# A change to a kernel

A Trainium2 kernel in raw Bass for eight cores. Each change is traced through the code before it is run; then its result is given, and at the end why.

## The inputs

From the reference program:

~~~python
kernel_name = 'mk_prb_d2_jaxref_r8_24f289'
~~~

The reference program's inputs, by name, type and shape, before any split over the cores:

~~~text
L0_attn_x: float32 [16, 512, 128]
L0_attn_Q: float32 [64, 128, 16]
L0_attn_K: float32 [64, 128, 16]
L0_attn_V: float32 [64, 128, 16]
L0_attn_W: float32 [128, 64, 16]
L0_ffn_w_gate: int32 [384, 128]
L0_ffn_w_up: int32 [384, 128]
L0_ffn_w_down: int32 [128, 384]
L1_attn_Wq: float32 [128, 128]
L1_attn_Wv: float32 [128, 128]
L1_attn_Wo: float32 [128, 128]
L1_attn_bo: float32 [128]
L1_ffn_router_w: float32 [8, 128]
L1_ffn_w_gate: float32 [8, 256, 128]
L1_ffn_w_up: float32 [8, 256, 128]
L1_ffn_w_down: float32 [8, 128, 256]
~~~

## The kernel

This version passes the check below. Parts that the changes do not touch are left out, as marked.

~~~python
from contextlib import ExitStack
import numpy as np
import concourse.bass as bass
from concourse import mybir
F32 = mybir.dt.float32
F16 = mybir.dt.float16
BF16 = mybir.dt.bfloat16
I32 = mybir.dt.int32
ALU = mybir.AluOpType
ACT = mybir.ActivationFunctionType
AX_X = mybir.AxisListType.X
P = 128
CORES = 8
ALL_BATCH, SEQ, D = 16, 512, 128
BATCH = ALL_BATCH // CORES
NB = SEQ // P
NT = BATCH * NB
H = 16
DQ = 64
NPAIR = H // 2
UNITS = BATCH * NPAIR
# ... lines 22 to 25 left out
DH = D // H
STRIP = 32
NG = H * STRIP // P
GH = P // STRIP
MAXIMA = NB * GH
GROUPS = BATCH * NG
ROT_BASE = 10000.0
EPS = 1e-5
ROOT_BITS = 0x5F3759DF
INT_SCALE = float(np.float32(1.0 / 127.0))
QK_SCALE = float(np.float32((DQ / D) ** 0.5 / DQ ** 0.5))
OUT_SCALE = 1.0 / H
ROT_SCALE = float(np.float32(DH ** -0.5))
# ... lines 39 to 45 stand in the diff
    emb = np.concatenate([freqs, freqs], axis=-1)
    cos, sin = np.cos(emb), np.sin(emb)
    sign = np.where(np.arange(DH) < DH // 2, -1.0, 1.0).astype(np.float32)
    sin_signed = sin * sign
    k = cos + sin_signed
    k_hi = k.astype(np.float16)
    k_lo = (k - k_hi.astype(np.float32)).astype(np.float16)
    keys = np.zeros((P, GH, 2, SEQ), np.float16)
# ... lines 54 to 62 left out
def wait(eng, sem, value):
    if value > 0:
        eng.wait_ge(sem, value)
class Core:
    pass
def build(nc, dram, out):
    c = Core()
    c.dram, c.out = dram, out
    with ExitStack() as ctx:
# ... lines 72 to 74 left out
        c.xT = [sb("xT_hi", [P, BATCH * SEQ], F16), sb("xT_lo", [P, BATCH * SEQ], F16)]
        c.ident = sb("ident", [P, P])
# ... lines 77 to 95 left out
        psum = ctx.enter_context(nc.psum_tensor("psum", [P, 8 * 512], F32))
        c.banks = lambda first, n=1: psum[:, first * 512:(first + n) * 512]
# ... lines 98 to 104 left out
        c.norm0 = Norm(nc, c, ctx, "norm0", (5, 7))
        c.norm1 = Norm(nc, c, ctx, "norm1", (7, 0), newton=4)
        c.ffn0 = Gated(nc, c, ctx, "ffn0", 1, c.ffn, c.ffn_down, NHID, gate=(2, 3, 5), up=(0, 4, 2), out=(1,),
                       first_batch=1)
        c.experts = Gated(nc, c, ctx, "moe", E, c.moe, c.moe_down, NFH, gate=(6, 2), up=(7, 3), out=(4, 5),
                          last_out=(0, 1, 5, 6))
        with ExitStack() as layer0:
# ... lines 112 to 116 left out
            c.weights = Weights(nc, c, ctx, layer0)
# ... lines 118 to 121 left out
def warm_up(nc, c, pe, count):
    for _ in range(count):
        pe.matmul(c.banks(2)[:, 0:P], c.identb[:, :], c.identb[:, :], start=True, stop=True)
def program(nc, c):
    w, norm0, at0, ffn, at1, experts, beside = (
        c.weights, c.norm0, c.attention0, c.ffn0, c.attention1, c.experts, c.beside)
    expert_units = range(BATCH * E)
    x_added = at1.nth("after", "out")
    with nc.Block() as block:
        @block.sync
        def _(sp):
            w.load_first(sp)
            for u in range(UNITS):
                at0.move(sp, u)
                w.load_later(sp, u)
            experts.store(sp)
        @block.tensor
# ... lines 139 to 145 stand in the diff
            at0.tensor_turn_last(pe)
            at0.project_out(pe, at0.last - 1)
            pe.wait_ge(at0.exp_done, 3 * 2 * UNITS)
            ffn.tensor_gate_up(pe, 0, 0)
            w.wait_constants(pe)
# ... lines 151 to 171 left out
                    if u == 1:
                        at1.project_out(pe, "after")
                    experts.tensor_down(pe, u - 1)
            experts.tensor_down_last(pe, expert_units[-1])
        @block.scalar
# ... lines 177 to 183 stand in the diff
            beside.scalar(act, UNITS - 1, 1)
            at0.scalar_turn_last(act)
            ffn.scalar_tanh(act, 0, 0)
            ffn.scalar_tanh(act, 0, 1)
            ffn.scalar_tanh(act, 0, 2)
# ... lines 189 to 194 left out
            for u in expert_units:
                if u > 0:
                    for k in range(NFH):
                        experts.scalar_silu(act, u, k)
                        if u == 1 and k == 0:
                            at1.scalar_last_out(act)
                for k in range(NFH):
# ... lines 202 to 211 stand in the diff
            at1.vector_maxima(dve, range(0, 4))
            ffn.vector_multiply(dve, 0, 0)
            at1.vector_maxima(dve, range(4, 6))
            ffn.vector_multiply(dve, 0, 1)
            at1.vector_maxima(dve, range(6, at1.AHEAD))
# ... lines 217 to 223 left out
            for u in expert_units:
                if u > 0:
# ... lines 226 to 230 left out
                    if u == 1:
                        at1.add(dve, "after", BATCH - 1)
                    experts.vector_mix(dve, u - 1, at1.spare_emptied, x_added)
            experts.vector_mix(dve, BATCH * E - 1, at1.spare_emptied, x_added)
        @block.gpsimd
        def _(pool):
            w.constants(pool)
            pool.wait_ge(norm0.lo_done, 1)
# ... lines 239 to 244 left out
            c.norm1.newton(pool, 0)
            c.norm1.normalise(pool, 0)
# ... lines 247 to 259 left out
class Weights:
    QUARTER = H // 4 * 2 * DQ
    def __init__(self, nc, c, ctx, layer0):
        def sb(name, shape, dt=F32):
            return layer0.enter_context(nc.sbuf_tensor(f"loaded_{name}", shape, dt))
        def sem(name):
            return ctx.enter_context(nc.semaphore(f"w_{name}"))
        self.c = c
        self.qk, self.v, self.w = sb("qk", [P, H * 2 * DQ]), sb("v", [P, H * DQ]), sb("w", [P, NPAIR * D])
        self.ffn_int, self.ffn = sb("ffn_int", [P, 2 * HID], I32), sb("ffn", [P, 2 * HID])
# ... lines 270 to 276 stand in the diff
        self.hi_done, self.first_split = sem("hi_done"), sem("first_split")
        self.pool_hi, self.pool_scaled, self.split_done = sem("pool_hi"), sem("pool_scaled"), sem("split_done")
        self.piece_hi, self.piece_split = sem("piece_hi"), sem("piece_split")
        self.ident_ready = sem("ident_ready")
        qk = [a[:, :, :].rearrange("p h d -> p (h d)") for a in c.QK]
        self.first = self.qk[:, 0:self.QUARTER], [a[:, 0:self.QUARTER] for a in qk]
        quarters = [slice(n * self.QUARTER, (n + 1) * self.QUARTER) for n in range(4)]
        w = [a[:, :, :].rearrange("p h d -> p (h d)") for a in c.W]
        halves = [slice(n * NPAIR * D // 2, (n + 1) * NPAIR * D // 2) for n in range(2)]
        self.rest = [
            ("v", "v", 16, self.v[:, :], [a[:, :] for a in c.VT]),
            ("qk1", "qk1", 16, self.qk[:, quarters[1]], [a[:, quarters[1]] for a in qk]),
            ("w0", "w", 16, self.w[:, halves[0]], [a[:, halves[0]] for a in w]),
            ("w", "w", 16, self.w[:, halves[1]], [a[:, halves[1]] for a in w]),
# ... lines 291 to 297 left out
        pairs = [slice(e, e + 2) for e in range(0, E, 2)]
# ... lines 299 to 305 left out
    def wait_pieces(self, eng):
        eng.wait_ge(self.piece_split, len(self.pieces))
    def split_pieces(self, pool, first, end):
        for n in range(first, end):
# ... lines 310 to 312 left out
            pool.tensor_scalar(hi, src, 1.0, 1.0, ALU.mult, ALU.mult).then_inc(self.piece_hi, 1)
            pool.wait_ge(self.piece_hi, n + 1)
            pool.tensor_tensor(lo, src, hi, ALU.subtract).then_inc(self.piece_split, 1)
    def wait_split(self, eng, name):
        eng.wait_ge(self.split_done, [r[0] for r in self.rest].index(name) + 1)
    def wait_constants(self, eng):
        eng.wait_ge(self.loaded["constants"], 16 * (4 + GH))
# ... lines 320 to 330 stand in the diff
    def load_later(self, sp, step):
        c, dram, loaded = self.c, self.c.dram, self.loaded
        if step == 0:
            sp.dma_start(self.ffn_int[:, :], dram["ffn"]).then_inc(loaded["ffn"], 16)
            sp.dma_start(self.down_int[:, :], dram["ffn_down"]).then_inc(loaded["ffn"], 16)
        elif step == 1:
            sp.dma_start(self.wqv[:, :, :], dram["wqv"]).then_inc(loaded["layer1"], 16)
            sp.dma_start(self.router[:, :], dram["router"]).then_inc(loaded["layer1"], 16)
            sp.dma_start(c.wo[:, :], dram["wo"]).then_inc(loaded["constants"], 16)
            sp.dma_start(c.bo[:, :], dram["L1_attn_bo"].rearrange("(a d) -> a d", a=1).broadcast_to([P, D])
                         ).then_inc(loaded["constants"], 16)
            sp.dma_start(c.rot[:, :, :, :], dram["rot"]).then_inc(loaded["constants"], 16)
            sp.dma_start(c.rank[:, :], dram["rank"]).then_inc(loaded["constants"], 16)
        elif step < 6:
            at = slice((step - 2) * E // 4, (step - 1) * E // 4)
            sp.dma_start(self.moe[:, at, :, :], dram["moe"][:, at, :, :]).then_inc(
                loaded[f"moe{step - 2}"], 16)
        elif step < 8:
            at = slice((step - 6) * E // 2, (step - 5) * E // 2)
            sp.dma_start(self.moe_down[:, at, :, :], dram["moe_down"][:, at, :, :]).then_inc(
                loaded[f"moe_down{step - 6}"], 16)
        elif step < 8 + GH:
            s = step - 8
            sp.dma_start(c.keys[:, s, :, :], dram["keys"][:, s, :, :]).then_inc(loaded["constants"], 16)
    def load_quarter(self, eng, n):
        at = slice(n * self.QUARTER, (n + 1) * self.QUARTER)
        eng.dma_start(self.qk[:, at], self.c.dram["qk"][:, at]).then_inc(self.loaded[f"qk{n}"], 16)
    def high_half(self, act):
        src, (hi, _) = self.first
        act.wait_ge(self.loaded["qk0"], 16)
        act.activation(hi, src, ACT.Copy).then_inc(self.hi_done, 1)
    def low_half(self, dve):
        src, (hi, lo) = self.first
        dve.wait_ge(self.hi_done, 1)
        dve.tensor_tensor(lo, src, hi, ALU.subtract).then_inc(self.first_split, 1)
    def constants(self, pool):
        c, ready = self.c, self.ident_ready
        pool.memset(c.ident[:, :], 0.0).then_inc(ready, 1)
        pool.memset(c.causal[:, :], 0.0).then_inc(ready, 1)
        pool.wait_ge(ready, 2)
        pool.affine_select(out=c.ident[:, :], in_=c.ident[:, :], compare_op=ALU.not_equal, fill=1.0,
# ... lines 372 to 375 left out
        pool.tensor_copy(c.identb[:, :], c.ident[:, :]).then_inc(ready, 1)
        pool.tensor_copy(c.ident16[:, :], c.ident[:, :]).then_inc(ready, 1)
    def split(self, pool, first, end):
        for n in range(first, end):
# ... lines 380 to 383 left out
            if name == "ffn":
                pool.tensor_scalar(self.ffn[:, :], self.ffn_int[:, :], INT_SCALE, 1.0, ALU.mult, ALU.mult)
                pool.tensor_scalar(self.down[:, :], self.down_int[:, :], INT_SCALE, 1.0, ALU.mult, ALU.mult
                                   ).then_inc(self.pool_scaled, 1)
                pool.wait_ge(self.pool_scaled, 1)
                pool.wait_ge(self.c.attention0.prob_ready, self.BEFORE_SPLIT[name] + 1)
            pool.tensor_scalar(hi, src, 1.0, 1.0, ALU.mult, ALU.mult).then_inc(self.pool_hi, 1)
            pool.wait_ge(self.pool_hi, n + 1)
# ... lines 392 to 398 stand in the diff
        def sem(n):
            return ctx.enter_context(nc.semaphore(f"{name}_{n}"))
        self.c, self.steps = c, self.ROOT + newton * self.NEWTON
        self.stats = sb("stats", [P, NT, 6])
        self.means, self.var, self.rstd, self.t0, self.t1 = (
# ... lines 404 to 411 stand in the diff
    def statistics(self, dve, b, x_ready, count):
        for step in range(self.steps):
            self.step(dve, b, step, x_ready, count)
    def step(self, dve, b, step, x_ready, count):
        c, chain = self.c, self.chain
        means, var, rstd, t0, t1 = self.of(b)
# ... lines 418 to 425 stand in the diff
        dve.wait_ge(chain, self.steps * b + step)
        if step == 1:
            dve.tensor_tensor(means, mean[:, :, 0], mean[:, :, 1], ALU.add)
            dve.tensor_tensor(t0, mean[:, :, 0], mean[:, :, 1], ALU.subtract)
            dve.tensor_tensor(t1, spread[:, :, 0], spread[:, :, 1], ALU.add).then_inc(chain, 1)
        elif step == 2:
            dve.tensor_scalar(means, means, 0.5, None, ALU.mult)
            dve.tensor_tensor(t0, t0, t0, ALU.mult)
            dve.tensor_scalar(t1, t1, 1.0 / D, EPS, ALU.mult, ALU.add).then_inc(chain, 1)
        elif step == 3:
# ... lines 436 to 450 stand in the diff
                                     ).then_inc(chain, 1)
    def newton(self, pool, b):
        _, var, rstd, t0, t1 = self.of(b)
        chain, done = self.chain, self.ROOT
        for _ in range(self.NEWTON):
            pool.wait_ge(chain, self.steps * b + done)
            pool.tensor_tensor(t0, rstd, rstd, ALU.mult).then_inc(chain, 1)
            pool.wait_ge(chain, self.steps * b + done + 1)
            pool.tensor_tensor(t1, t0, var, ALU.mult).then_inc(chain, 1)
            pool.wait_ge(chain, self.steps * b + done + 2)
            pool.tensor_scalar(t0, t1, -0.5, 1.5, ALU.mult, ALU.add).then_inc(chain, 1)
            pool.wait_ge(chain, self.steps * b + done + 3)
            pool.tensor_tensor(rstd, t0, rstd, ALU.mult).then_inc(chain, 1)
            done += 4
    def normalise(self, eng, b):
        c = self.c
# ... lines 467 to 477 stand in the diff
    def high_half(self, act, b, turned, count):
        act.wait_ge(turned, count)
        act.activation(self.c.xT[0][:, b * SEQ:(b + 1) * SEQ], self.bank[b], ACT.Copy).then_inc(self.hi_done, 1)
    def low_half(self, dve, b, done):
        at = slice(b * SEQ, (b + 1) * SEQ)
        dve.wait_ge(self.hi_done, b + 1)
        dve.tensor_tensor(self.c.xT[1][:, at], self.bank[b], self.c.xT[0][:, at], ALU.subtract).then_inc(done, 1)
# ... lines 485 to 493 left out
class Attention0:
    SHARE = ((3,), (2, 0), (1,))
    TURNS = (((0, 0),), ((1, 0), (3, 3 * P)), ((2, 0),))
    MOVES = 4
    def __init__(self, nc, c, ctx, memory):
        def sb(n, shape, dt=F32):
            return memory.enter_context(nc.sbuf_tensor(f"at0_{n}", shape, dt))
        def sem(n):
            return ctx.enter_context(nc.semaphore(f"at0_{n}"))
        self.c = c
        self.first, self.last = Unit(0), Unit(UNITS - 1)
        self.halves = [sb(f"halves{j}", [P, 2, SEQ], F16) for j in range(2)]
# ... lines 506 to 513 left out
        self.first_bank = [[c.banks(n)[0:DQ, :] for n in pair] for pair in ((0, 6), (7, 5))]
# ... lines 515 to 519 left out
        self.qk_ready, self.val_ready, self.s_ready, self.pT_ready, self.y_ready, self.z_ready = map(
            sem, ("qk_ready", "val_ready", "s_ready", "pT_ready", "y_ready", "z_ready"))
        self.hi_done, self.exp_done, self.pT_copied, self.val_copied, self.y_hi_done = map(
            sem, ("hi_done", "exp_done", "pT_copied", "val_copied", "y_hi_done"))
        self.max_done, self.lo_done, self.sums_inverted, self.prob_ready, self.y_lo_done, self.z_added = map(
            sem, ("max_done", "lo_done", "sums_inverted", "prob_ready", "y_lo_done", "z_added"))
        self.first_ready, self.first_hi, self.first_lo = map(sem, ("first_ready", "first_hi", "first_lo"))
        self.moved = [sem(f"moved{j}") for j in range(2)]
# ... lines 528 to 530 left out
    def xT(self, n, unit, at, size):
        first = unit.batch * SEQ + at
        return self.c.xT[n][:, first:first + size]
    def project_qk(self, pe, unit, j):
# ... lines 535 to 537 left out
        if unit.pair == 0 and j == 0:
            pe.wait_ge(c.norm0.lo_done, unit.batch + 1)
        if unit.batch == 0 and head % 4 == 0:
            if head == 0:
                pe.wait_ge(c.weights.first_split, 1)
            else:
                c.weights.wait_split(pe, f"qk{head // 4}")
# ... lines 545 to 550 left out
        if g >= 4:
            pe.wait_ge(self.lo_done, g - 2)
# ... lines 553 to 556 left out
    def project_values(self, pe, unit):
        c, u = self.c, unit.number
        if u == 0:
            c.weights.wait_split(pe, "v")
            pe.wait_ge(self.lo_done, 1)
# ... lines 562 to 567 left out
    def scores(self, pe, unit, j):
        c, u = self.c, unit.number
        g = 2 * u + j
        if g == 0:
            pe.wait_ge(c.weights.ident_ready, 5)
# ... lines 573 to 588 left out
    def turn(self, pe, unit, j, k):
        g = 2 * unit.number + j
        bank, keys = self.pT_bank[k], self.TURNS[k]
        pe.wait_ge(self.prob_ready, g + 1)
        wait(pe, self.pT_copied, 3 * (g - 1) + k + 1)
        if bank is self.pT_bank[2]:
            self.c.beside.wait_left(pe, (unit.number, j))
        for kb, at in keys:
            for i in range(kb, NB):
                mm = pe.transpose(bank[:, at + (i - kb) * P:at + (i - kb + 1) * P],
                                  self.prob[j][i][:, kb * P:(kb + 1) * P], self.c.ident[:, :])
        mm.then_inc(self.pT_ready, 1)
# ... lines 601 to 610 left out
    def project_out(self, pe, unit):
        c, u = self.c, unit.number
        if u == 0:
            c.weights.wait_split(pe, "w")
# ... lines 615 to 650 left out
    def first_halves(self, n):
        j, is_key = divmod(n, 2)
        query, key, halves = self.query[j][0:DQ, :], self.key[j][0:DQ, :, :], self.halves[j][0:DQ, :, :]
        return (key[:, 0], key[:, 1]) if is_key else (query, halves[:, 1])
    def first_high(self, act, n):
        act.wait_ge(self.first_ready, n + 1)
        act.activation(self.first_halves(n)[0], self.first_bank[n // 2][n % 2], ACT.Copy, scale=QK_SCALE
                       ).then_inc(self.first_hi, 1)
    def qk_high(self, act, unit, j):
# ... lines 660 to 662 left out
        act.activation(self.halves[j][:, 0, :], self.qk_bank(unit, j), ACT.Copy, scale=QK_SCALE
                       ).then_inc(self.hi_done, 1)
# ... lines 665 to 672 left out
    def copy_turned(self, act, unit, j, k):
        u = unit.number
        bank, keys = self.pT_bank[k], self.TURNS[k]
        wait(act, self.y_ready, u)
        act.wait_ge(self.pT_ready, 3 * (2 * u + j) + k + 1)
        for kb, at in keys:
            op = act.activation(self.probT[j][kb][:, :], bank[:, at:at + SEQ - kb * P], ACT.Copy)
        op.then_inc(self.pT_copied, 1)
    def y_high(self, act, unit):
# ... lines 682 to 684 left out
        act.activation(self.yT[0][:, :], self.mix_bank, ACT.Copy).then_inc(self.y_hi_done, 1)
# ... lines 686 to 721 left out
    def first_low(self, dve, n):
        hi, lo = self.first_halves(n)
        dve.wait_ge(self.first_hi, n + 1)
        dve.scalar_tensor_tensor(out=lo, in0=self.first_bank[n // 2][n % 2], scalar=QK_SCALE, in1=hi, op0=ALU.mult,
                                 op1=ALU.subtract).then_inc(self.first_lo, 1)
    def qk_low(self, dve, unit, j):
        dve.wait_ge(self.hi_done, 2 * unit.number + j - 1)
        dve.scalar_tensor_tensor(out=self.halves[j][:, 1, :], in0=self.qk_bank(unit, j), scalar=QK_SCALE,
                                 in1=self.halves[j][:, 0, :], op0=ALU.mult, op1=ALU.subtract
                                 ).then_inc(self.lo_done, 1)
# ... lines 732 to 747 left out
    def y_low(self, dve, unit):
        dve.wait_ge(self.y_hi_done, unit.number + 1)
        dve.tensor_tensor(self.yT[1][:, :], self.mix_bank, self.yT[0][:, :], ALU.subtract).then_inc(self.y_lo_done, 1)
    def add(self, dve, unit):
# ... lines 752 to 755 left out
        dve.scalar_tensor_tensor(out=x, in0=self.mix_bank.rearrange("p (t d) -> p t d", d=D), scalar=OUT_SCALE,
                                 in1=x, op0=ALU.mult, op1=ALU.add).then_inc(self.z_added, 1)
# ... lines 758 to 780 left out
    def move(self, sp, u):
        for j in range(2 if u else 0):
            sp.wait_ge(self.lo_done, 2 * u + j - 1)
            wait(sp, self.s_ready, 3 * (2 * u + j - 1))
            q, k = self.halves[j][0:DQ, :, :], self.halves[j][DQ:P, :, :]
            for n in range(2):
                rows = slice(n * DQ, (n + 1) * DQ)
                sp.dma_start(self.query[j][rows, :], q[:, n, :]).then_inc(self.moved[j], 16)
                sp.dma_start(self.key[j][rows, :, :], k).then_inc(self.moved[j], 16)
class Gated:
    def __init__(self, nc, c, ctx, name, n_experts, weights, down, n_hid, gate, up, out, last_out=(),
                 first_batch=0):
        def sem(n):
            return ctx.enter_context(nc.semaphore(f"{name}_{n}"))
        self.c, self.n_experts, self.weights, self.down, self.n_hid = c, n_experts, weights, down, n_hid
# ... lines 796 to 798 left out
        self.gate_ready, self.up_ready, self.gated_done, self.product_done, self.hi_done, self.lo_done = map(
            sem, ("gate_ready", "up_ready", "gated_done", "product_done", "hi_done", "lo_done"))
        self.out_ready, self.added, self.stored = map(sem, ("out_ready", "added", "stored"))
        self.gate_taken, self.curve_raised = map(sem, ("gate_taken", "curve_raised"))
# ... lines 803 to 805 left out
        for m, (bank, ready, emptied) in enumerate(((self.gate[k], self.gate_ready, self.gated_done),
                                                    (self.up[k], self.up_ready, self.product_done))):
# ... lines 808 to 811 left out
    def tensor_down(self, pe, u, tiles=range(NB)):
        e, j, out = u % self.n_experts, u % 2, self.out[u % len(self.out)]
        pe.wait_ge(self.lo_done, self.n_hid * (u + 1))
        wait(pe, self.added, u - 1)
# ... lines 816 to 823 left out
    def tensor_down_last(self, pe, u):
        e, j = u % self.n_experts, u % 2
        wait(pe, self.added, u - 1)
        for k in range(self.n_hid):
            pe.wait_ge(self.lo_done, self.n_hid * u + k + 1)
# ... lines 829 to 838 left out
    def scalar_tanh(self, act, u, k):
        act.wait_ge(self.gate_ready, self.n_hid * u + k + 1)
        act.activation(self.c.act_gate[k][:, :], self.gate[k], ACT.Tanh, scale=0.5)
        act.activation(self.c.product[k][:, :], self.gate[k], ACT.Copy, scale=0.5).then_inc(self.gate_taken, 1)
    def gpsimd_gate(self, pool, u, k):
        curve, half_gate = self.c.act_gate[k][:, :], self.c.product[k][:, :]
        pool.wait_ge(self.gate_taken, self.n_hid * u + k + 1)
        pool.tensor_scalar(curve, curve, 1.0, 1.0, ALU.add, ALU.mult).then_inc(self.curve_raised, 1)
        pool.wait_ge(self.curve_raised, self.n_hid * u + k + 1)
        pool.tensor_tensor(curve, half_gate, curve, ALU.mult).then_inc(self.gated_done, 1)
    def scalar_high(self, act, u, k):
        act.wait_ge(self.product_done, self.n_hid * u + k + 1)
        wait(act, self.out_ready, u - 1)
        act.activation(self.c.hidden[u % 2][k][0][:, :], self.c.product[k][:, :], ACT.Copy).then_inc(self.hi_done, 1)
    def gpsimd_high(self, pool, u, k):
        pool.wait_ge(self.product_done, self.n_hid * u + k + 1)
        pool.tensor_scalar(self.c.hidden[u % 2][k][0][:, :], self.c.product[k][:, :], 1.0, 1.0, ALU.mult, ALU.mult
                           ).then_inc(self.hi_done, 1)
    def low(self, eng, u, k):
        hi, lo = self.c.hidden[u % 2][k]
        eng.wait_ge(self.hi_done, self.n_hid * u + k + 1)
        eng.tensor_tensor(lo[:, :], self.c.product[k][:, :], hi[:, :], ALU.subtract).then_inc(self.lo_done, 1)
    def vector_multiply(self, dve, u, k):
        dve.wait_ge(self.gated_done, self.n_hid * u + k + 1)
        dve.wait_ge(self.up_ready, self.n_hid * u + k + 1)
        wait(dve, self.lo_done, self.n_hid * (u - 1) + k + 1)
        dve.tensor_tensor(self.c.product[k][:, :], self.c.act_gate[k][:, :], self.up[k], ALU.mult
                          ).then_inc(self.product_done, 1)
    def vector_add(self, dve, u, earlier, count):
        dve.wait_ge(self.out_ready, u + 1)
        dve.wait_ge(earlier, count)
        b = self.first_batch + u
        x = self.c.x[:, b * NB:(b + 1) * NB, :]
        dve.tensor_tensor(x, self.out[u % len(self.out)].rearrange("p (t d) -> p t d", d=D), x, ALU.add
                          ).then_inc(self.added, 1)
    def vector_mix(self, dve, u, earlier, count):
        c, b, e = self.c, self.first_batch + u // self.n_experts, u % self.n_experts
        dve.wait_ge(self.out_ready, u + 1)
        dve.wait_ge(earlier, count)
        wait(dve, self.added, u)
        for t in range(NB):
            x = c.x[:, b * NB + t, :]
            out = (self.last_out[t][:, 0:P] if u == BATCH * self.n_experts - 1 else
                   self.out[u % len(self.out)][:, t * P:(t + 1) * P])
            op = dve.scalar_tensor_tensor(out=x, in0=out, scalar=c.dense_w[:, b * NB + t, e:e + 1], in1=x,
                                          op0=ALU.mult, op1=ALU.add)
        op.then_inc(self.added, 1)
    def store(self, sp):
        out = self.c.out.rearrange("b (t p) d -> p (b t) d", p=P)
        for b in range(BATCH):
            sp.wait_ge(self.added, self.n_experts * (b + 1))
            sp.dma_start(out[:, b * NB:(b + 1) * NB, :], self.c.x[:, b * NB:(b + 1) * NB, :]).then_inc(self.stored, 16)
        sp.wait_ge(self.stored, 16 * BATCH)
class Beside:
# ... lines 893 to 900 stand in the diff
            return ctx.enter_context(nc.semaphore(f"beside_{n}"))
        self.c, self.bank = c, c.banks(7)
        self.norms = [(c.norm0, 1), (c.norm1, 0)]
        self.curve, self.half_gate, self.gated = (t[:, :] for t in c.act_gate)
        self.hidden = c.hidden[0]
        self.gate_ready, self.gate_taken, self.curve_raised, self.gated_ready = map(
            sem, ("gate_ready", "gate_taken", "curve_raised", "gated_ready"))
        self.up_ready, self.product_ready, self.hi_done, self.lo_done, self.out_ready, self.added = map(
            sem, ("up_ready", "product_ready", "hi_done", "lo_done", "out_ready", "added"))
        self.queries_ready, self.queries_taken, self.packed_turned, self.queries_turned = map(
            sem, ("queries_ready", "queries_taken", "packed_turned", "queries_turned"))
    def wait_left(self, pe, at):
        if at in self.GATE:
            pe.wait_ge(self.gate_taken, self.GATE[at] + 1)
        elif at in self.UP:
            pe.wait_ge(self.product_ready, self.UP[at] + 1)
        elif at == self.DOWN:
            pe.wait_ge(self.added, 1)
        elif at in self.TURNS:
            norm, b = self.norms[self.TURNS[at]]
            pe.wait_ge(norm.lo_done, b + 1)
        elif at == self.QUERIES:
            pe.wait_ge(self.queries_taken, 1)
        elif at in self.TURN_QUERIES:
            pe.wait_ge(self.queries_turned, self.TURN_QUERIES.index(at) + 1)
    def tensor(self, pe, u, window):
        c, at = self.c, (u, window)
        if at in (*self.GATE, *self.UP, self.DOWN, *self.TURNS, self.QUERIES, *self.TURN_QUERIES):
            pe.wait_ge(c.attention0.pT_copied, 6 * u + 3 * window)
        if at in self.GATE or at in self.UP:
            m, k, ready = (0, self.GATE[at], self.gate_ready) if at in self.GATE else (1, self.UP[at], self.up_ready)
            if at in self.GATE and k == 0:
                c.weights.wait_split(pe, "ffn_down")
# ... lines 934 to 937 left out
        elif at == self.DOWN:
            pe.wait_ge(self.lo_done, NHID)
# ... lines 940 to 946 left out
        elif at in self.TURNS:
            norm, b = self.norms[self.TURNS[at]]
            norm.turn(pe, b).then_inc(norm.turned, 1)
        elif at == self.QUERIES:
            c.weights.wait_split(pe, "wqv")
            pe.wait_ge(c.norm1.lo_done, 1)
# ... lines 953 to 957 left out
        elif at in self.TURN_QUERIES:
# ... lines 959 to 967 left out
    def scalar(self, act, u, window):
        c, at = self.c, (u, window)
        if at in self.GATE:
            act.wait_ge(self.gate_ready, self.GATE[at] + 1)
            wait(act, self.product_ready, self.GATE[at])
            act.activation(self.curve, self.bank, ACT.Tanh, scale=0.5)
            act.activation(self.half_gate, self.bank, ACT.Copy, scale=0.5).then_inc(self.gate_taken, 1)
        elif at in self.TURNS:
            norm, b = self.norms[self.TURNS[at]]
            norm.high_half(act, b, norm.turned, b + 1)
        elif at == self.QUERIES:
            act.wait_ge(self.queries_ready, 1)
            act.activation(c.q[:, :, :, :].rearrange("p t h d -> p (t h d)"), self.bank, ACT.Copy
                           ).then_inc(self.queries_taken, 1)
        elif at in self.TURN_QUERIES:
            pair = self.TURN_QUERIES.index(at)
            act.wait_ge(self.packed_turned, pair + 1)
            act.activation(c.qT[:, 2 * pair:2 * pair + 2, :].rearrange("p g t -> p (g t)"), self.bank.bitcast(F16),
                           ACT.Copy).then_inc(self.queries_turned, 1)
    def vector(self, dve, u, place):
        c = self.c
        if place == self.TAKE and (u, 0) in self.UP:
# ... lines 990 to 992 left out
            dve.tensor_tensor(c.product[k][:, :], self.gated, self.bank, ALU.mult).then_inc(self.product_ready, 1)
        elif place == self.TAKE and (u, 0) == self.DOWN:
            dve.wait_ge(self.out_ready, 1)
            dve.wait_ge(c.attention0.z_added, NPAIR)
            x = c.x[:, 0:NB, :]
            dve.tensor_tensor(x, self.bank.rearrange("p (t d) -> p t d", d=D), x, ALU.add).then_inc(self.added, 1)
        elif place == self.TAKE and (u, 0) in self.TURNS:
# ... lines 1000 to 1008 stand in the diff
            hi, lo = (self.hidden[k][n][:, :] for n in range(2))
            pool.wait_ge(self.gate_taken, k + 1)
            pool.tensor_scalar(self.curve, self.curve, 1.0, 1.0, ALU.add, ALU.mult).then_inc(self.curve_raised, 1)
            pool.wait_ge(self.curve_raised, k + 1)
            pool.tensor_tensor(self.gated, self.half_gate, self.curve, ALU.mult).then_inc(self.gated_ready, 1)
            pool.wait_ge(self.product_ready, k + 1)
            pool.tensor_scalar(hi, c.product[k][:, :], 1.0, 1.0, ALU.mult, ALU.mult).then_inc(self.hi_done, 1)
            pool.wait_ge(self.hi_done, k + 1)
            pool.tensor_tensor(lo, c.product[k][:, :], hi, ALU.subtract).then_inc(self.lo_done, 1)
            if k < 2:
                c.weights.split_pieces(pool, k, k + 1)
class Routing:
    PER_CHOICE = 13
    STEPS = 2 * PER_CHOICE + 1
    def __init__(self, nc, c, ctx, bank):
        def sb(n, shape):
            return ctx.enter_context(nc.sbuf_tensor(f"route_{n}", shape, F32))
        def sem(n):
            return ctx.enter_context(nc.semaphore(f"route_{n}"))
        self.c, self.bank = c, bank[:, 0:NT * E].rearrange("p (t e) -> p t e", e=E)
        self.size, self.rest, self.tmp, self.gap, self.keep, self.gate, self.first, self.second = (
            sb(n, [P, NT, E]) for n in ("size", "rest", "tmp", "gap", "keep", "gate", "first", "second"))
        self.top, self.best, self.total, self.inv = (sb(n, [P, NT]) for n in ("top", "best", "total", "inv"))
        self.chain, self.gap_ready, self.gate_ready = map(sem, ("chain", "gap_ready", "gate_ready"))
    def tensor(self, pe):
        c = self.c
        for i in range(NT):
# ... lines 1036 to 1039 left out
    def take_scores(self, dve, filled, count, emptied):
        dve.wait_ge(filled, count)
        dve.tensor_copy(self.c.score[:, :, :], self.bank).then_inc(emptied, 1)
        dve.wait_ge(emptied, count)
# ... lines 1044 to 1046 left out
    def vector(self, dve, step):
        c, chain = self.c, self.chain
# ... lines 1049 to 1053 left out
        wait(dve, chain, step)
        if step == self.STEPS - 1:
            dve.tensor_tensor(c.dense_w[:, :, :], c.dense_w[:, :, :], tmp, ALU.add).then_inc(chain, 1)
# ... lines 1057 to 1063 left out
        elif n == 0:
            dve.scalar_tensor_tensor(out=rest, in0=self.first[:, :, :], scalar=MASKED, in1=score,
                                     op0=ALU.mult, op1=ALU.add).then_inc(chain, 1)
# ... lines 1067 to 1070 left out
        elif n == 3:
            dve.tensor_tensor(gap, wide(top), score, ALU.subtract).then_inc(chain, 1)
# ... lines 1073 to 1075 left out
        elif n == 5:
            dve.tensor_tensor(gap, wide(top), s, ALU.subtract).then_inc(self.gap_ready, 1)
            dve.tensor_tensor(tmp, s, wide(top), ALU.is_equal).then_inc(chain, 1)
        elif n == 6:
            dve.tensor_tensor(chosen, tmp, c.rank[:, :].rearrange("p (a e) -> p a e", a=1).broadcast_to([P, NT, E]),
                              ALU.mult).then_inc(chain, 1)
# ... lines 1082 to 1085 left out
        elif n == 9:
            dve.wait_ge(self.gate_ready, choice + 1)
            dve.tensor_tensor(tmp, gate, keep, ALU.mult).then_inc(chain, 1)
        elif n == 10:
            dve.tensor_reduce(total, tmp, AX_X, ALU.add).then_inc(chain, 1)
        elif n == 11:
            dve.reciprocal(inv, total).then_inc(chain, 1)
        elif n == 12:
            out = tmp if choice else c.dense_w[:, :, :]
            dve.tensor_tensor(out, chosen, wide(inv), ALU.mult).then_inc(chain, 1)
class Attention1:
# ... lines 1097 to 1103 left out
    AHEAD = 7
    STEPS = (5, 5, 5, 5, 5, 5, 4, 4, 4, 4, 4, 4, 4, 4, 4, 4)
# ... lines 1106 to 1109 left out
    def __init__(self, nc, c, ctx):
        def sb(n, shape, dt=F32):
            return ctx.enter_context(nc.sbuf_tensor(f"at1_{n}", shape, dt))
        def sem(n):
            return ctx.enter_context(nc.semaphore(f"at1_{n}"))
# ... lines 1115 to 1128 left out
        self.max_scored, self.scored, self.y_ready, self.spare_filled = map(
            sem, ("max_scored", "scored", "y_ready", "spare_filled"))
        self.max_done, self.max_hi_done, self.max_packed, self.y_copied, self.exp_done, self.spare_emptied = map(
            sem, ("max_done", "max_hi_done", "max_packed", "y_copied", "exp_done", "spare_emptied"))
        self.cleared, self.rotating, self.rotated_ready = map(
            sem, ("cleared", "rotating", "rotated_ready"))
        self.strips_copied, self.values_ready, self.inverted, self.bias_added = map(
            sem, ("strips_copied", "values_ready", "inverted", "bias_added"))
# ... lines 1137 to 1153 left out
    def due(self, group, s):
        step = GH * group + s
        first = self.AHEAD + sum(self.STEPS[:step]) + GH * max(0, step - len(self.STEPS))
        count = self.STEPS[step] if step < len(self.STEPS) else GH
# ... lines 1158 to 1164 left out
    def project(self, pe, at, use, b, n):
        c = self.c
        self.fill(pe, at, use)
        for t in range(NB):
            first = b * SEQ + t * P
# ... lines 1170 to 1182 left out
    def turn_max(self, pe, at, use, group, packed, rows=slice(0, P)):
# ... lines 1184 to 1200 left out
    def max_scores(self, pe, n):
# ... lines 1202 to 1204 left out
        if k == 0:
            if b == 0:
                pe.wait_ge(self.c.beside.queries_turned, g // 2 + 1)
            else:
                pe.wait_ge(self.spare_emptied, self.nth(b - 1, f"turn {g // 2}"))
# ... lines 1210 to 1212 left out
    def scores(self, pe, group, s, half):
# ... lines 1214 to 1216 left out
        wait(pe, self.exp_done, 2 * GH * group + 2 * s + half - 1)
# ... lines 1218 to 1256 left out
    def tensor(self, pe):
        self.c.weights.wait_pieces(pe)
        for group in range(GROUPS):
            b, g = divmod(group, NG)
            for s in range(GH):
# ... lines 1262 to 1269 left out
                for use in uses:
                    if use == "queries":
                        self.project(pe, b, use, b + 1, 0)
                    elif use == "norm":
                        self.fill(pe, b, use)
                        self.c.norm1.turn(pe, b + 1).then_inc(self.spare_filled, 1)
# ... lines 1276 to 1291 left out
                if (group, s) == (0, 0):
                    pe.wait_ge(self.c.ffn0.product_done, NHID)
# ... lines 1294 to 1317 left out
    def take(self, act, at, use, out, src):
        act.wait_ge(self.spare_filled, self.nth(at, use))
        act.activation(out, src, ACT.Copy).then_inc(self.spare_emptied, 1)
# ... lines 1321 to 1338 left out
    def exponentials(self, act, group, s, half):
        wait(act, self.y_ready, group - 1)
        act.wait_ge(self.scored, 2 * GH * group + 2 * s + half + 1)
        act.activation(self.probT[group % 2][:, s, 2 * half:2 * half + 2, :].rearrange("p k t -> p (k t)"),
                       self.s_bank[half], ACT.Exp, scale=ROT_SCALE).then_inc(self.exp_done, 1)
    def copy_y(self, act, group):
        act.wait_ge(self.y_ready, group + 1)
        act.activation(self.y[group % 2][:, :], self.y_bank, ACT.Copy).then_inc(self.y_copied, 1)
# ... lines 1347 to 1384 left out
    def pack_maxima(self, eng, group, heads, packed):
        b, g = divmod(group, NG)
        eng.wait_ge(self.max_done, MAXIMA * group + NB * heads.stop)
        eng.wait_ge(self.strips_copied, 2 * b + (2 if g == NG - 1 else 1))
        if group == 1 and heads.start > 0:
            eng.wait_ge(self.spare_filled, self.nth("pair", (1, 0)))
        if group == 0 and heads.start > 0:
            eng.wait_ge(self.spare_filled, self.nth(0, f"head {heads.start - 1}"))
        at, neg_max = self.packed_max[:, g, :, heads, :], self.neg_max[group % 2][:, :, heads]
        eng.tensor_copy(at[:, :, :, 3 * DH], neg_max).then_inc(self.max_hi_done, 1)
        eng.wait_ge(self.max_hi_done, packed)
        eng.tensor_tensor(at[:, :, :, 3 * DH + 1], neg_max, at[:, :, :, 3 * DH], ALU.subtract
                          ).then_inc(self.max_packed, 1)
    def pack_pair(self, eng, group, pair):
        heads = slice(pair * GH // 2, (pair + 1) * GH // 2)
        self.pack_maxima(eng, group, heads, self.pair_packed(group, pair))
    def take_sums(self, dve, at, group):
# ... lines 1402 to 1407 left out
        dve.tensor_tensor(self.mixed[:, :, g * GH:(g + 1) * GH, :], src[:, :, :, 0:DH], inv, ALU.mult
                          ).then_inc(self.spare_emptied, 1)
    def add(self, dve, at, b):
# ... lines 1411 to 1413 left out
        dve.tensor_tensor(x, self.spare.rearrange("p (t d) -> p t d", d=D), x, ALU.add).then_inc(self.spare_emptied, 1)
    def vector_maxima(self, dve, due):
        for n in due:
            self.maxima(dve, n)
            group, k = divmod(n, MAXIMA)
            if n in self.PACK_HEADS:
                s = self.PACK_HEADS.index(n)
                self.pack_maxima(dve, 0, slice(s, s + 1), s + 1)
            elif k % (MAXIMA // 2) == MAXIMA // 2 - 1 and 0 < group < NG:
                self.pack_pair(dve, group, k // (MAXIMA // 2))
# ... lines 1424 to 1430 stand in the diff
        for group in range(GROUPS):
            b, g = divmod(group, NG)
            for s in range(GH):
                due = self.quarters(group, s)
                self.vector_maxima(dve, due[0] + due[1])
                if (group, s) == (0, 0):
                    self.c.attention0.add(dve, self.c.attention0.last)
                if (group, s) == self.NORM:
                    self.c.ffn0.vector_add(dve, 0, self.c.attention0.z_added, UNITS)
                for use in self.uses(b, (g, s)):
                    if use.startswith("sums"):
                        self.take_sums(dve, b, group - 2)
                    elif use == "norm":
                        self.c.norm1.low_half(dve, b + 1, self.spare_emptied)
                    elif use == "out":
                        self.add(dve, b, b - 1)
# ... lines 1447 to 1455 left out
    def rotate(self, eng, lo, hi, rotating, n, done):
        c, half, heads = self.c, DH // 2, slice(lo, hi)
        q, rotated, crossed, packed = (t[:, :, heads, :] for t in (self.q, self.rotated, self.crossed, self.packed))
        def table(k, first, last):
            return c.rot[:, k, :, first:last].rearrange("p t (a d) -> p t a d", a=1).broadcast_to(
                [P, NB, hi - lo, last - first])
        eng.tensor_tensor(rotated, q, table(0, 0, DH), ALU.mult)
        eng.tensor_tensor(crossed[:, :, :, 0:half], q[:, :, :, half:DH], table(1, 0, half), ALU.mult)
        eng.tensor_tensor(crossed[:, :, :, half:DH], q[:, :, :, 0:half], table(1, half, DH), ALU.mult
                          ).then_inc(rotating, 1)
        eng.wait_ge(rotating, n + 1)
        eng.tensor_tensor(packed[:, :, :, 0:DH], rotated, crossed, ALU.add)
        eng.tensor_tensor(packed[:, :, :, 2 * DH:3 * DH], rotated, crossed, ALU.add)
        eng.tensor_tensor(rotated, rotated, crossed, ALU.add).then_inc(rotating, 1)
        eng.wait_ge(rotating, n + 2)
        eng.tensor_tensor(packed[:, :, :, DH:2 * DH], rotated, packed[:, :, :, 0:DH], ALU.subtract).then_inc(done, 1)
    def copy_strips(self, pool, b):
        for g, n in ((0, NG - 1), (NG - 1, 1)):
# ... lines 1474 to 1476 left out
            pool.tensor_tensor(self.packed_max[:, g:g + n, :, :, :].rearrange("p g t h s -> p t g (h s)"),
                               self.packed[:, :, g * GH:(g + n) * GH, :].rearrange("p t (g h) s -> p t g (h s)", g=n),
                               self.zero[:, :, :, :].broadcast_to([P, NB, n, GH * STRIP]), ALU.add
                               ).then_inc(self.strips_copied, 1)
    def gpsimd_first(self, pool):
        self.c.weights.wait_constants(pool)
        pool.wait_ge(self.cleared, 2)
        pool.wait_ge(self.c.beside.queries_taken, 1)
        self.rotate(pool, 0, H, self.rotating, 0, self.rotated_ready)
        self.copy_strips(pool, 0)
    def gpsimd(self, pool):
# ... lines 1488 to 1494 stand in the diff
        for b in range(1, BATCH):
            pool.wait_ge(self.spare_emptied, self.nth(b - 1, "queries"))
            self.rotate(pool, 0, H, self.rotating, 2 * b, self.rotated_ready)
            self.copy_strips(pool, b)
# ... lines 1499 to 1531 left out
~~~

## The check

Each version is built for the chip and then run in the instruction-level simulator with its race detector on. The run must end, and the outputs must be finite and agree with the reference within bounds. A version can fail by a data race, a semaphore race, a deadlock, NaN or inf, wrong values, a read of memory that it has not written, or a refusal by the build. The simulator fills memory that was never written with NaN and refuses most reads of bytes that still belong to an earlier tile.

## Change 1, to the kernel above

~~~diff
--- before.py
+++ after.py
@@ -39,7 +39,7 @@
 JITTER = float(np.float32(2.0 * 0.01))
 MASKED = -1e30
 HALVES = ((0, 0), (0, 1), (1, 0))
-WARM_UP = (56, 24)
+WARM_UP = (88, 14)
 def tables():
     inv = (1.0 / np.float32(ROT_BASE) ** (np.arange(0, DH, 2, dtype=np.float32) / np.float32(DH))).astype(np.float32)
     freqs = np.arange(SEQ, dtype=np.float32)[:, None] * inv[None, :]
@@ -139,7 +139,7 @@
         def _(pe):
             pe.wait_ge(w.ident_ready, 5)
             warm_up(nc, c, pe, WARM_UP[0])
-            norm0.turn(pe, 0).then_inc(norm0.turned, 1)
+            norm0.first_turn(pe)
             warm_up(nc, c, pe, WARM_UP[1])
             at0.tensor_first(pe)
             at0.tensor_units(pe)
@@ -177,7 +177,7 @@
         def _(act):
             w.load_quarter(act, 0)
             w.high_half(act)
-            norm0.high_half(act, 0, norm0.turned, 0 + 1)
+            norm0.first_high(act)
             at0.scalar_first(act)
             at0.scalar_units(act)
             at0.copy_values(act, at0.last)
@@ -202,10 +202,10 @@
                     experts.scalar_high(act, u, k)
         @block.vector
         def _(dve):
-            norm0.statistics(dve, 0, w.x_loaded[0], 16)
+            norm0.statistics(dve, 0, w.x_landed, 16)
             norm0.normalise(dve, 0)
             w.low_half(dve)
-            norm0.low_half(dve, 0, norm0.lo_done)
+            norm0.first_low(dve)
             at0.vector_first(dve)
             at0.vector_units(dve)
             at0.add(dve, at0.last - 1)
@@ -270,7 +270,7 @@
         self.down_int, self.down = sb("down_int", [P, HID], I32), sb("down", [P, HID])
         self.wqv, self.router = sb("wqv", [P, 2, D]), sb("router", [P, E])
         self.moe, self.moe_down = sb("moe", [P, E, 2, FH]), sb("moe_down", [P, E, NFH, D])
-        self.x_loaded = [sem(f"x_loaded{b}") for b in range(BATCH)]
+        self.x_landed = [sem(f"x_landed{t}") for t in range(NT - NB + 1)]
         self.loaded = {n: sem(f"{n}_loaded") for n in ("qk0", "qk1", "qk2", "qk3", "v", "w", "ffn", "layer1", "moe0", "moe1",
                                                        "moe2", "moe3", "moe_down0", "moe_down1",
                                                        "constants")}
@@ -320,11 +320,13 @@
     def load_first(self, sp):
         c, dram, loaded = self.c, self.c.dram, self.loaded
         x = dram["L0_attn_x"].rearrange("b (t p) d -> p (b t) d", p=P)
-        sp.dma_start(c.x[:, 0:NB, :], x[:, 0:NB, :]).then_inc(self.x_loaded[0], 16)
-        sp.wait_ge(self.x_loaded[0], 16)
+        for t in range(NB):
+            sp.dma_start(c.x[:, t, :], x[:, t, :]).then_inc(self.x_landed[t], 16)
+        for t in range(NB):
+            sp.wait_ge(self.x_landed[t], 16)
         sp.dma_start(self.v[:, :], dram["v"]).then_inc(loaded["v"], 16)
         self.load_quarter(sp, 1)
-        sp.dma_start(c.x[:, NB:NT, :], x[:, NB:NT, :]).then_inc(self.x_loaded[1], 16)
+        sp.dma_start(c.x[:, NB:NT, :], x[:, NB:NT, :]).then_inc(self.x_landed[NB], 16)
         sp.dma_start(self.w[:, :], dram["w"]).then_inc(loaded["w"], 16)
         for n in range(2, 4):
             self.load_quarter(sp, n)
@@ -392,7 +394,7 @@
             pool.tensor_tensor(lo, src, hi, ALU.subtract).then_inc(self.split_done, 1)
 class Norm:
     NEWTON = 3
-    ROOT = 4 + 2
+    ROOT = 4 + 1
     def __init__(self, nc, c, ctx, name, banks, newton=3):
         def sb(n, shape):
             return ctx.enter_context(nc.sbuf_tensor(f"{name}_{n}", shape, F32))
@@ -404,8 +406,9 @@
             sb(n, [P, NT]) for n in ("means", "var", "rstd", "t0", "t1"))
         self.normed = [sb(f"normed{b}", [P, NB, D]) for b in range(BATCH)]
         self.bank = [c.banks(n) for n in banks]
-        self.chain, self.normed_ready, self.turned, self.hi_done, self.lo_done = map(
-            sem, ("chain", "normed_ready", "turned", "hi_done", "lo_done"))
+        self.half_bank = [c.banks(n) for n in (5, 3)]
+        self.chain, self.normed_ready, self.turned, self.hi_done, self.lo_done, self.first_turned, self.first_hi = map(
+            sem, ("chain", "normed_ready", "turned", "hi_done", "lo_done", "first_turned", "first_hi"))
     def of(self, b):
         at = slice(b * NB, (b + 1) * NB)
         return [t[:, at] for t in (self.means, self.var, self.rstd, self.t0, self.t1)]
@@ -418,8 +421,10 @@
         at = slice(b * NB, (b + 1) * NB)
         mean, spread = self.stats[:, at, 1:5:3], self.stats[:, at, 2:6:3]
         if step == 0:
-            dve.wait_ge(x_ready, count)
-            for i in range(b * NB, (b + 1) * NB):
+            for t in range(NB):
+                if t < len(x_ready):
+                    dve.wait_ge(x_ready[t], count)
+                i = b * NB + t
                 op = dve.bn_stats(self.stats[:, i, :], c.x[:, i, :])
             op.then_inc(chain, 1)
             return
@@ -436,15 +441,12 @@
             dve.scalar_tensor_tensor(out=var, in0=t0, scalar=0.25, in1=t1, op0=ALU.mult, op1=ALU.add
                                      ).then_inc(chain, 1)
         elif step == 4:
-            dve.tensor_scalar(t0.bitcast(I32), var.bitcast(I32), 1, None, ALU.logical_shift_right
+            dve.tensor_scalar(rstd.bitcast(I32), var.bitcast(I32), -0.5, ROOT_BITS, ALU.mult, ALU.add
                               ).then_inc(chain, 1)
-        elif step == 5:
-            dve.tensor_scalar(rstd.bitcast(I32), t0.bitcast(I32), -1, ROOT_BITS, ALU.mult, ALU.add
-                              ).then_inc(chain, 1)
-        elif step % 3 == 0:
+        elif step % 3 == 2:
             dve.scalar_tensor_tensor(out=t0, in0=rstd, scalar=-0.5, in1=rstd, op0=ALU.mult, op1=ALU.mult
                                      ).then_inc(chain, 1)
-        elif step % 3 == 1:
+        elif step % 3 == 0:
             dve.tensor_tensor(t1, t0, var, ALU.mult).then_inc(chain, 1)
         else:
             dve.scalar_tensor_tensor(out=rstd, in0=t1, scalar=1.5, in1=rstd, op0=ALU.add, op1=ALU.mult
@@ -467,11 +469,34 @@
         means, _, rstd, _, _ = self.of(b)
         eng.wait_ge(self.chain, self.steps * (b + 1))
         for t in range(NB):
-            op = eng.tensor_scalar(self.normed[b][:, t, :], c.x[:, b * NB + t, :], means[:, t:t + 1],
-                                   rstd[:, t:t + 1], ALU.subtract, ALU.mult)
-        op.then_inc(self.normed_ready, 1)
+            eng.tensor_scalar(self.normed[b][:, t, :], c.x[:, b * NB + t, :], means[:, t:t + 1],
+                                   rstd[:, t:t + 1], ALU.subtract, ALU.mult).then_inc(self.normed_ready, 1)
+    def halves(self):
+        half = SEQ // 2
+        return [(slice(n * half, (n + 1) * half), self.half_bank[n][:, 0:half]) for n in range(2)]
+    def first_turn(self, pe):
+        for t in range(NB):
+            n, at = divmod(t, NB // 2)
+            pe.wait_ge(self.normed_ready, t + 1)
+            mm = pe.transpose(self.half_bank[n][:, at * P:(at + 1) * P], self.normed[0][:, t, :], self.c.ident[:, :])
+            if t == NB // 2 - 1:
+                mm.then_inc(self.first_turned, 1)
+        mm.then_inc(self.turned, 1)
+    def first_high(self, act):
+        (first, first_bank), (second, second_bank) = self.halves()
+        act.wait_ge(self.first_turned, 1)
+        act.activation(self.c.xT[0][:, first], first_bank, ACT.Copy).then_inc(self.first_hi, 1)
+        act.wait_ge(self.turned, 1)
+        act.activation(self.c.xT[0][:, second], second_bank, ACT.Copy).then_inc(self.hi_done, 1)
+    def first_low(self, dve):
+        (first, first_bank), (second, second_bank) = self.halves()
+        dve.wait_ge(self.first_hi, 1)
+        dve.tensor_tensor(self.c.xT[1][:, first], first_bank, self.c.xT[0][:, first], ALU.subtract)
+        dve.wait_ge(self.hi_done, 1)
+        dve.tensor_tensor(self.c.xT[1][:, second], second_bank, self.c.xT[0][:, second], ALU.subtract
+                          ).then_inc(self.lo_done, 1)
     def turn(self, pe, b):
-        pe.wait_ge(self.normed_ready, b + 1)
+        pe.wait_ge(self.normed_ready, NB * (b + 1))
         for t in range(NB):
             mm = pe.transpose(self.bank[b][:, t * P:(t + 1) * P], self.normed[b][:, t, :], self.c.ident[:, :])
         return mm
@@ -893,8 +918,8 @@
     GATE, UP = {(4 + k, 1): k for k in range(NHID)}, {(5 + k, 0): k for k in range(NHID)}
     DOWN, QUERIES, TURN_QUERIES = (9, 0), (12, 1), ((14, 1), (15, 1))
     TURNS = {(3, 0): 0, (12, 0): 1}
-    STEPS0 = {(0, 0): (0, 1, 2), (0, 3): (3, 4, 5), (1, 0): (6, 7, 8), (1, 3): (9, 10, 11), (2, 0): (12, 13, 14)}
-    STEPS1 = {(10, 0): (0,), (10, 2): (1, 2), (10, 3): (3, 4), (10, 4): (5,)}
+    STEPS0 = {(0, 0): (0, 1, 2), (0, 3): (3, 4, 5), (1, 0): (6, 7, 8), (1, 3): (9, 10, 11), (2, 0): (12, 13)}
+    STEPS1 = {(10, 0): (0,), (10, 2): (1, 2), (10, 3): (3, 4)}
     TAKE = 3
     def __init__(self, nc, c, ctx):
         def sem(n):
@@ -1000,9 +1025,9 @@
             norm, b = self.norms[self.TURNS[u, 0]]
             norm.low_half(dve, b, norm.lo_done)
         for step in self.STEPS0.get((u, place), ()):
-            c.norm0.step(dve, 1, step, c.weights.x_loaded[1], 16)
+            c.norm0.step(dve, 1, step, c.weights.x_landed[NB:], 16)
         for step in self.STEPS1.get((u, place), ()):
-            c.norm1.step(dve, 0, step, self.added, 1)
+            c.norm1.step(dve, 0, step, [self.added], 1)
     def gpsimd(self, pool):
         c = self.c
         for k in range(NHID):
@@ -1424,7 +1449,7 @@
             for step in range((n - self.NORM_FROM) * self.NORM_AFTER_EACH,
                               (n + 1 - self.NORM_FROM) * self.NORM_AFTER_EACH):
                 if 0 <= step < Norm.ROOT:
-                    self.c.norm1.step(dve, 1, step, self.c.ffn0.added, 1)
+                    self.c.norm1.step(dve, 1, step, [self.c.ffn0.added], 1)
             if 0 <= n - self.routing_from < Routing.STEPS:
                 self.routing.vector(dve, n - self.routing_from)
     def vector(self, dve):
@@ -1488,7 +1513,7 @@
         c = self.c
         c.norm1.newton(pool, 1)
         c.norm1.normalise(pool, 1)
-        pool.wait_ge(c.norm1.normed_ready, BATCH)
+        pool.wait_ge(c.norm1.normed_ready, NT)
         pool.tensor_tensor(c.x[:, :, :], c.x[:, :, :],
                            c.bo[:, :].rearrange("p (a d) -> p a d", a=1).broadcast_to([P, NT, D]), ALU.add
                            ).then_inc(self.bias_added, 1)
~~~

### Trace

1. Hunks in order.
- `WARM_UP` becomes (88, 14); bank 2 only.
- PE calls `norm0.first_turn`, ACT `first_high`, DVE `first_low`.
- `x_loaded` (2 semaphores) becomes `x_landed` (NT - NB + 1 = 5).
- `load_first` splits batch 0 into four DMAs.
- `ROOT` goes from 6 to 5.
- Norm gains `half_bank` (banks 5 and 3) and semaphores `first_turned`, `first_hi`.
- Step 0 takes a list of semaphores.
- The seed becomes one instruction, and the step residues shift.
- `normalise` increments once per tile, and `turn` waits for NB*(b+1).
- `STEPS0` and `STEPS1` shrink; callers pass lists; the pool waits for `normed_ready` at NT.

2. Loads. NB = 4 and NT = 8, so `x_landed` has indices 0..4. Batch 0 uses 0..3, one DMA each, 16 each. Batch 1 uses `self.x_landed[NB]`, index 4. No semaphore carries two DMAs, so 16 can only mean that one transfer has landed in full. SP waits on all four, then continues; nothing it waits for depends on another engine. Source `x[:, t, :]` and destination `c.x[:, t, :]` are both [128, 128], tile t of batch 0.

3. Step 0. For batch 0 `x_ready` has five entries; t = 0..3 all satisfy `t < len(x_ready)`, so each `bn_stats` on tile t follows the wait for tile t. For batch 1, `c.weights.x_landed[NB:]` has length 1: t = 0 waits on index 4, and t = 1..3 are covered by that same DMA of `NB:NT`. For norm1 the lists `[self.added]` and `[self.c.ffn0.added]` have length 1, waited with count 1 before tile 0. Index i = b*4 + t gives 0..3 or 4..7. Each printed caller passes a list.

4. Chain arithmetic. norm0: steps = 5 + 3*3 = 14, numbered 0..13. Step 4 writes `rstd`. Step 5 has 5 % 3 == 2 and writes t0 = -0.5*rstd*rstd; step 6 is residue 0, t1 = t0*var; step 7 is residue 1 and goes to `else`, rstd = (t1+1.5)*rstd. The middle trip 8, 9, 10 and the last 11, 12, 13 repeat this. `STEPS0` lists 0..13 exactly, so the chain reaches 28 for batch 1, and `normalise` waits for `self.steps * (b + 1)` = 14 or 28.
norm1: `newton=4` gives 5 + 12 = 17. `STEPS1` covers 0..4, chain 5. The pool starts at done = 5 and makes three trips of four increments: 9, 13, 17. For b = 1 DVE runs steps 0..4 under `step < Norm.ROOT`, reaching 22; the pool takes it to 34 = 17*2. Nothing waits for a value that is never reached.

5. Could norm1's batch 1 step 0, which returns before the chain wait, mix its increment with the pool's Newton for batch 0? It waits for `ffn0.added`. The DVE queue puts it after `Beside` work, including `norm.low_half(dve, 0, ...)` at (12, 0), which needs the batch 0 turn and so `normed_ready` at 4. That increment comes only after chain 17. The order stands.

6. The seed. `dve.tensor_scalar(rstd.bitcast(I32), var.bitcast(I32), -0.5, ROOT_BITS, ALU.mult, ALU.add)`. Does a fractional immediate fit an integer operand? The Trainium skill on VectorE says that compute is fp32 internally, that integer operands are converted, and that immediates are fp32 whatever the other dtype. For var near 1, bits 1065353216 times -0.5 plus about 1597463007 give about 1064786399. Values there have an fp32 granularity of 64, so the result is an integer that differs from the classic seed by some tens of units in the last place, a relative error near 1e-5 or less. The old pair had the same fp32 rounding through its multiply and add. Three Newton trips wipe this out. The sign is positive and there is no int32 overflow. Both operations are arithmetic, so bit mode and arithmetic mode are not mixed. `rstd` is written at step 4 before step 5 waits for chain 5 and reads it. t0 held its last value in step 3 and is rewritten in step 5; nothing reads a stale t0.

7. Per-tile normalise. Four instructions, four increments: batch 0 reaches 4, batch 1 reaches 8. `first_turn` waits for 1, 2, 3, 4 and reads `self.normed[0][:, t, :]`; each tile is covered by its own increment from the in-order DVE queue. `turn` for b = 0 waits for 4, for b = 1 for 8. The pool wait before the in-place bias add on `c.x` is `NT` = 8, so all eight of norm1's pool reads of `c.x` have completed, the cross-core rule for consecutive Pool instructions included. Any other reader of `normed_ready` would be in lines left out; none is printed.

8. PSUM in the first turn. t = 0, 1: `divmod(t, 2)` gives n = 0, bank 5, columns 0..127 and 128..255; t = 1 increments `first_turned`. t = 2, 3: n = 1, bank 3, same columns; t = 3 increments `turned`.
- ACT waits for `first_turned` 1 and reads bank 5 while PE may write bank 3: different banks, so no collision.
- DVE waits for `first_hi` 1 and reads bank 5 while ACT may read bank 3: different banks again.
- DVE reads bank 3 only after `hi_done` 1, which ACT's read of bank 3 increments.
The PE meanwhile runs 14 warm-up matmuls in bank 2. The first 88 are also in bank 2.

9. Is bank 3 or 5 reused too early? `first_bank` names (0, 6) and (7, 5), and bank 3 appears in later attention use. All that work consumes `xT`; `project_qk` prints `pe.wait_ge(c.norm0.lo_done, unit.batch + 1)` at pair 0, j 0. `lo_done` comes from the second DVE subtraction, behind the first in the strict FIFO, and both PSUM reads precede it. The body of `tensor_first` is left out, so its own wait is not visible; as bank 5 was norm0's bank already, the protection needed for it existed, and bank 3 is released by the same increment. Before that point PE has only warm-up work printed.

10. `xT` coverage: halves 0..255 and 256..511 in both hi and lo, so batch 0 is complete. The transposes overwrite, and two 128-column transposes in one bank do not accumulate. DVE takes one PSUM input per subtraction. Column slices of 256 match on both sides.

11. Counts for later users. norm0 `turned` is 1 after `first_turn`; batch 1's `high_half` waits for 2. `hi_done` is 1, then 2; `lo_done` is 1, then 2. norm1 keeps `turn(pe, 0)` with `turned` 1.

12. Deadlock check. PE waits on DVE normalise; DVE waits on loads and then `w.low_half`, which needs ACT `high_half`, which needs the ACT-issued quarter 0. ACT `first_high` follows and needs PE only. DVE `first_low` needs ACT. No cycle. The pool's wait for `lo_done` 1 comes after `w.constants`, which supplies `ident_ready` 5. Seven more semaphores join the printed population. Names `norm0_first_hi` and `at0_first_hi` differ; no method shares a name with an attribute.

13. Weighing. No fault was followed to a failure. The riskiest new access is DVE and ACT reading bank 3, closed by `lo_done` on the second subtraction and the `project_qk` wait; next is the fractional immediate on int32, closed by the fp32 compute rule. Residual doubt lies in lines left out (`tensor_first`, other users of `normed_ready` or `x_loaded`). The forecast is a pass.

Verdict before the run: it passes the check (chance of passing: 87 in 100).

### Result

The version passed the check. It also gave the right result on a Trainium2 chip.

## Why change 1 passed

A near version failed with a data race:

~~~text
PsumBankConflict: PSUM bank conflict (core 0): Activation READ(psum) and the earlier PE WRITE(psum) both use PSUM bank 5, partitions 0-31, and nothing orders them: the earlier instruction is PE instruction #92 and engine Activation is only synchronized with PE instructions through #90.
Prior Instruction I-367 :  PE Matmult wait:S[norm0_normed_ready]>=4 out=[dt.float32@psum_set+2944:[[4096, 128], [1, 128]]] in=[dt.float32@ident_set:[[128, 128], [1, 128]], dt.float32@norm0_normed0_set+384:[[512, 128], [1, 128]]] start_tensor_calc=True stop_tensor_calc=True is_transpose=True tile_size=(128, 128) tile_position=(0, 0)  update:S[norm0_turned]++1
[cut]
~~~

From that version to this one:

~~~diff
--- before.py
+++ after.py
@@ -407,6 +407,7 @@
         self.normed = [sb(f"normed{b}", [P, NB, D]) for b in range(BATCH)]
         self.bank = [c.banks(n) for n in banks]
-        self.chain, self.normed_ready, self.turned, self.hi_done, self.lo_done, self.half_turned, self.half_hi = map(
-            sem, ("chain", "normed_ready", "turned", "hi_done", "lo_done", "half_turned", "half_hi"))
+        self.half_bank = [c.banks(n) for n in (5, 3)]
+        self.chain, self.normed_ready, self.turned, self.hi_done, self.lo_done, self.first_turned, self.first_hi = map(
+            sem, ("chain", "normed_ready", "turned", "hi_done", "lo_done", "first_turned", "first_hi"))
     def of(self, b):
         at = slice(b * NB, (b + 1) * NB)
@@ -471,23 +472,27 @@
             eng.tensor_scalar(self.normed[b][:, t, :], c.x[:, b * NB + t, :], means[:, t:t + 1],
                                    rstd[:, t:t + 1], ALU.subtract, ALU.mult).then_inc(self.normed_ready, 1)
+    def halves(self):
+        half = SEQ // 2
+        return [(slice(n * half, (n + 1) * half), self.half_bank[n][:, 0:half]) for n in range(2)]
     def first_turn(self, pe):
         for t in range(NB):
+            n, at = divmod(t, NB // 2)
             pe.wait_ge(self.normed_ready, t + 1)
-            mm = pe.transpose(self.bank[0][:, t * P:(t + 1) * P], self.normed[0][:, t, :], self.c.ident[:, :])
+            mm = pe.transpose(self.half_bank[n][:, at * P:(at + 1) * P], self.normed[0][:, t, :], self.c.ident[:, :])
             if t == NB // 2 - 1:
-                mm.then_inc(self.half_turned, 1)
+                mm.then_inc(self.first_turned, 1)
         mm.then_inc(self.turned, 1)
     def first_high(self, act):
-        half = SEQ // 2
-        act.wait_ge(self.half_turned, 1)
-        act.activation(self.c.xT[0][:, 0:half], self.bank[0][:, 0:half], ACT.Copy).then_inc(self.half_hi, 1)
+        (first, first_bank), (second, second_bank) = self.halves()
+        act.wait_ge(self.first_turned, 1)
+        act.activation(self.c.xT[0][:, first], first_bank, ACT.Copy).then_inc(self.first_hi, 1)
         act.wait_ge(self.turned, 1)
-        act.activation(self.c.xT[0][:, half:SEQ], self.bank[0][:, half:SEQ], ACT.Copy).then_inc(self.hi_done, 1)
+        act.activation(self.c.xT[0][:, second], second_bank, ACT.Copy).then_inc(self.hi_done, 1)
     def first_low(self, dve):
-        half = SEQ // 2
-        dve.wait_ge(self.half_hi, 1)
-        dve.tensor_tensor(self.c.xT[1][:, 0:half], self.bank[0][:, 0:half], self.c.xT[0][:, 0:half], ALU.subtract)
+        (first, first_bank), (second, second_bank) = self.halves()
+        dve.wait_ge(self.first_hi, 1)
+        dve.tensor_tensor(self.c.xT[1][:, first], first_bank, self.c.xT[0][:, first], ALU.subtract)
         dve.wait_ge(self.hi_done, 1)
-        dve.tensor_tensor(self.c.xT[1][:, half:SEQ], self.bank[0][:, half:SEQ], self.c.xT[0][:, half:SEQ], ALU.subtract
+        dve.tensor_tensor(self.c.xT[1][:, second], second_bank, self.c.xT[0][:, second], ALU.subtract
                           ).then_inc(self.lo_done, 1)
     def turn(self, pe, b):
~~~

The most fragile place is the overlap of the half-tile copies with the remaining transposes. `first_high` waits only for `first_turned`, set at t = 1, while PE may still write tiles 2 and 3. The line that keeps this legal is `self.half_bank = [c.banks(n) for n in (5, 3)]`. With `n, at = divmod(t, NB // 2)`, tiles 0 and 1 go to bank 5 and tiles 2 and 3 to bank 3. ACT reads bank 3 only after `turned`, and DVE only after `hi_done`.

The near version wrote all four tiles to `self.bank[0]`, bank 5. Its message names PE #92, waiting for `norm0_normed_ready` >= 4, at offset 2944 = 5*512 + 384: the t = 3 transpose. ACT was synchronized only through #90, two transposes earlier: t = 1, the one that increments `half_turned`. The message's line for the reader is cut, but the second-half copy waits for `turned`, which #92 itself increments, so the reader is the first-half copy, ordered only by `half_turned`. The columns are disjoint, yet the bank and partitions are the same.

The deciding rule is in the message and in the Trainium skill on PSUM: two engines must be ordered per bank and 32-partition quadrant, whatever the address. The skill describes such a collision on a chip as an error with wrong data; the near version's chip behaviour was not run.

The trace in hindsight. The forecast was right. Step 8 decided it: it put tiles 0 and 1 in bank 5, tiles 2 and 3 in bank 3, and paired each overlapping access with a different bank. Recounted: norm0 has 5 + 9 = 14 steps and reaches 28; norm1 has 17 and reaches 34; `normed_ready` ends at 8; seven semaphores are added; the seed's result spacing is 64. Step 9 rested on left-out lines, inferring the body of `tensor_first` and the release of bank 3 from the printed `project_qk` wait. The result settles that doubt, the unseen users of `normed_ready` and `x_loaded`, and, with the chip's right result, the fractional immediate on int32 operands of step 6.

To carry over. When a PSUM hand-off is split so that a reader starts on the first half while TensorE still writes the second, check that the halves lie in different banks (or quadrants); disjoint columns of one bank are not enough.
